# A change to a kernel

A Trainium2 kernel in raw Bass. Each change is traced through the code before it is run; then its result is given, and at the end why.

## The inputs

From the reference program:

~~~python
kernel_name = 'mk_prb_d1_jaxref_r8_34a4c9'
_drawn_inputs = setup_inputs
def setup_inputs(seed: int=0):
    np.random.seed(seed)
    _w = jnp.asarray
    def _L0_attn_setup():
        import jax, jax.numpy as jnp
        import numpy as np
        NUM_HEADS = 16
        HEAD_SIZE = 128
        def _alibi_mask(seq_len: int, num_heads: int) -> jnp.ndarray:
            if num_heads <= 8:
                slopes = jnp.asarray([1.0 / 2.0 ** i for i in range(num_heads)], dtype=jnp.float32)
            else:
                slopes = jnp.asarray([1.0 / 2.0 ** (i / 2.0) for i in range(num_heads)], dtype=jnp.float32)
            i = jnp.arange(seq_len)[:, None]
            j = jnp.arange(seq_len)[None, :]
            base = jnp.where(j <= i, -(i - j).astype(jnp.float32), -jnp.inf)
            return slopes[:, None, None] * base
        key = jax.random.key(seed)
        ks = jax.random.split(key, 5)
        H = 256
        s = 0.02
        return {'x': jax.random.normal(ks[0], (2, 256, H), dtype=jnp.float32), 'qkv_w': jax.random.normal(ks[1], (H, 3 * NUM_HEADS * HEAD_SIZE), dtype=jnp.float32) * s, 'qkv_b': jax.random.normal(ks[2], (3 * NUM_HEADS * HEAD_SIZE,), dtype=jnp.float32) * s, 'out_w': jax.random.normal(ks[3], (NUM_HEADS * HEAD_SIZE, H), dtype=jnp.float32) * s, 'out_b': jax.random.normal(ks[4], (H,), dtype=jnp.float32) * s}
    _L0_attn_in = _L0_attn_setup()
    def _L0_ffn_setup():
        import jax, jax.numpy as jnp
        import numpy as np
        HIDDEN = 256
        INTER = 688
        LUT_SIZE = 16
        def _ghost_linear(x, idx, lut):
            w = lut[idx]
            return jnp.einsum('bsh,oh->bso', x, w)
        key = jax.random.key(seed)
        k_x, k_lut, k_g, k_u, k_d = jax.random.split(key, 5)
        x = jax.random.normal(k_x, (2, 512, HIDDEN), dtype=jnp.float32)
        lut = jax.random.normal(k_lut, (LUT_SIZE,), dtype=jnp.float32) * 0.02
        gate_idx = jax.random.randint(k_g, (INTER, HIDDEN), 0, LUT_SIZE, dtype=jnp.int32)
        up_idx = jax.random.randint(k_u, (INTER, HIDDEN), 0, LUT_SIZE, dtype=jnp.int32)
        down_idx = jax.random.randint(k_d, (HIDDEN, INTER), 0, LUT_SIZE, dtype=jnp.int32)
        return {'x': x, 'lut': lut, 'gate_idx': gate_idx, 'up_idx': up_idx, 'down_idx': down_idx}
    _L0_ffn_in = _L0_ffn_setup()
    _d = {'L0_attn_x': _L0_attn_in['x'], 'L0_attn_qkv_w': _L0_attn_in['qkv_w'], 'L0_attn_qkv_b': _L0_attn_in['qkv_b'], 'L0_attn_out_w': _L0_attn_in['out_w'], 'L0_attn_out_b': _L0_attn_in['out_b'], 'L0_ffn_lut': _L0_ffn_in['lut'], 'L0_ffn_gate_idx': _L0_ffn_in['gate_idx'], 'L0_ffn_up_idx': _L0_ffn_in['up_idx'], 'L0_ffn_down_idx': _L0_ffn_in['down_idx']}
    _x0 = _d['L0_attn_x']
    _d['L0_attn_x'] = jax.random.normal(jax.random.fold_in(jax.random.key(seed), 1), (1, 1024, 256), dtype=_x0.dtype)
    del _x0
    return _d
def setup_inputs(seed=0):
    import zlib
    import numpy as np
    out = dict(_drawn_inputs(seed))
    spreads = {}
    factors = {'L0_attn_qkv_b': 2.88, 'L0_attn_out_b': 2.934}
    for name, (base, spread) in spreads.items():
        noise = np.random.default_rng([zlib.crc32(name.encode()), seed]).standard_normal(out[name].shape)
        drawn = base * np.exp(spread * noise) if base else spread * noise
        out[name] = jnp.asarray(drawn.astype(out[name].dtype))
    for name, factor in factors.items():
        out[name] = (out[name] * factor).astype(out[name].dtype)
    return out
~~~

## The kernel

This version passes the check below. Parts that the changes do not touch are left out, as marked.

~~~python
from contextlib import ExitStack
import concourse.bass as bass
from concourse import mybir
ALU = mybir.AluOpType
ACT = mybir.ActivationFunctionType
F32 = mybir.dt.float32
F32R = mybir.dt.float32r
I32 = mybir.dt.int32
U8 = mybir.dt.uint8
P = 128
S, HID, HEADS, D = 1024, 256, 16, 128
INTER, LUT = 688, 16
EPS = 1e-5
KT = HID // P
NT = S // P
HALF = 512
PAIRS = HEADS // 2
FT = -(-INTER // P)
MASKED = -1.0e38
LAG = 2
GROUPS = [-(-(i + 1) // 4) for i in range(NT)]
GROUPS_BEFORE = [sum(GROUPS[:i]) for i in range(NT + 1)]
HEAD_GROUPS = GROUPS_BEFORE[NT]
SLOT_W = [(i + 5) * P for i in range(4)]
SLOT_AT = [sum(SLOT_W[:i]) for i in range(4)]
PT_TIGHT, PT_ROW = 384, HALF
PT_HALF0 = 3 * PT_TIGHT + HALF
PT_WIDE = 2 * PT_HALF0
PT_COLS = PT_WIDE + 4 * PT_ROW
PIECE = 4 * P
PIECES = FT + FT * HID // PIECE
WF = PIECES * PIECE
LUT_PIECE = WF // NT
def pt_at(half, j):
    if half == 0:
        return PT_HALF0 + j * PT_TIGHT
    return PT_WIDE + j * PT_ROW if j < 4 else (j - 4) * PT_TIGHT
def pt_from(half, j):
    return min(max(0, j - 4 * half) * P, 2 * P)
UNITS = [
    (("_out0", 0), ("q1", 0), ("_out1", 1), ("k1", 1), ("nq0", 2), ("nk0", 2), ("_pv1", 3),
     ("v0", 4), ("v1", 4), ("_out2", 5), ("v2", 5), ("pv0", 6), ("v3", 6), ("_out3", 7)),
    (("q1", 0), ("k1", 1), ("_pv1", 3), ("nq0", 5), ("pv0", 6), ("nk0", 6)),
]
FIRST, STEADY, LAST = "first", "steady", "last"
def units_of(kind, p):
    return [(name, step) for name, step in UNITS[p]
            if not (kind == FIRST and p == 0 and name[0] == "_") and not (kind == LAST and p == 1 and name[0] == "n")]
def is_split(name):
    return "out" not in name
def counted(kind, only):
    return [(p, name) for p in range(2) for name, _ in units_of(kind, p) if only(name)]
def number(n, kind, p, name, only=lambda name: True):
    here = counted(kind, only).index((p, name)) + 1
    per = len(counted(STEADY, only))
    return n * per + 2 + here - (0 if kind == FIRST else per - len(counted(FIRST, only)))
def bank_of(kind, p, name):
    return (number(0 if kind == FIRST else 2, kind, p, name) - 1) % 2
def block_ffn(nc, x, w_qk, w_v, w_o, b_qkv, b_out, lut, idx, out):
    with ExitStack() as ctx:
        def sb(name, shape, dt=F32):
            return ctx.enter_context(nc.sbuf_tensor(name, shape, dt))
        def sem(name):
            return ctx.enter_context(nc.semaphore(name))
        acc = sb("acc", [P, NT, HID])
# ... lines 66 to 71 left out
        qk_raw = sb("qk_raw", [P, KT, 2 * D])
        qk_w = [sb(f"qk_w_{s}", [P, 2, KT, 2 * D], F32R) for s in ("hi", "lo")]
        v_raw = sb("v_raw", [P, KT, 2 * D])
# ... lines 75 to 78 left out
        alibi = sb("alibi", [P, 2, S])
        codes = sb("codes", [P, WF], U8)
        w_ffn = sb("w_ffn", [P, WF])
        term = sb("term", [P, 2, LUT_PIECE])
        ident = sb("ident", [P, P])
        bias = sb("bias", [P, HEADS, 3])
        bias_now = sb("bias_now", [P, 2, 3])
        table = sb("table", [P, LUT])
        entry = sb("entry", [P, LUT])
        slope = sb("slope", [P, HEADS])
        pad = sb("pad", [P, 4 * NT])
        neg_max = sb("neg_max", [P, 2 * NT])
        row_sum = sb("row_sum", [P, 2 * NT])
        inv_sum = sb("inv_sum", [P, 2 * NT])
# ... lines 93 to 95 left out
        ps_s = ctx.enter_context(nc.psum_tensor("ps_s", [P, 2, S], F32))
        ps_t = ctx.enter_context(nc.psum_tensor("ps_t", [P, 2, HALF], F32))
        ps_u = ctx.enter_context(nc.psum_tensor("ps_u", [P, 2, HALF], F32))
        x_landed, bias_landed, small_landed = [sem("x0_landed"), sem("x1_landed")], sem("bias_landed"), sem("small_landed")
        idx_landed, qk_landed = sem("idx_landed"), sem("qk_landed")
        v_landed, o_landed, stored = sem("v_landed"), sem("o_landed"), sem("stored")
        xn_turned, scores_done, p_turned = sem("xn_turned"), sem("scores_done"), sem("p_turned")
        unit_done, gate_up_done, down_done = sem("unit_done"), sem("gate_up_done"), sem("down_done")
        root_done, xn_hi, exp_done, p_hi = sem("root_done"), sem("xn_hi"), sem("exp_done"), sem("p_hi")
        unit_hi, qk_w_hi, v_w_hi, o_w_hi = sem("unit_hi"), sem("qk_w_hi"), sem("v_w_hi"), sem("o_w_hi")
        ffn_w_hi, silu_done, h_hi_done = sem("ffn_w_hi"), sem("silu_done"), sem("h_hi_done")
        ln_step, xn_ready, xn_lo = sem("ln_step"), sem("xn_ready"), sem("xn_lo")
        bias_ready = sem("bias_ready")
        cleared, codes_ready, alibi_ready = sem("cleared"), sem("codes_ready"), sem("alibi_ready")
        scores_masked, inv_ready, p_lo = sem("scores_masked"), sem("inv_ready"), sem("p_lo")
        unit_used, term_ready = sem("unit_used"), sem("term_ready")
        h_ready, h_lo_done, out_ready = sem("h_ready"), sem("h_lo_done"), sem("out_ready")
        iota_done, made, normed, term_added = sem("iota_done"), sem("made"), sem("normed"), sem("term_added")
        qk_w_lo, v_w_lo, o_w_lo, ffn_w_lo = sem("qk_w_lo"), sem("v_w_lo"), sem("o_w_lo"), sem("ffn_w_lo")
        block = ctx.enter_context(nc.Block())
        xn = work[:, 0:NT * HID].rearrange("p (t h) -> p t h", t=NT)
        def slot(i, width=None):
            at = SLOT_AT[i % 4]
            return work[:, at:at + (width or (i + 1) * P)]
        def turned(i, g):
            return range(4 * g, min(4 * g + 4, i + 1))
        def p_rows(part, i, g):
            half, js = i // 4, turned(i, g)
            at, step = pt_at(half, js[0]), (PT_ROW if half and g == 0 else PT_TIGHT)
            q = (i % 4) * P
            if step == PT_ROW:
                rows = p_t[part][:, at:at + 4 * step].rearrange("p (j q) -> p j q", q=step)
                return rows[:, 0:len(js), q:q + P]
            rows = p_t[part][:, at + q:at + q + len(js) * step].rearrange("p (j q) -> p j q", q=step)
            return rows[:, :, 0:P]
        def tile_no(n, p, i):
            return n * (2 * NT) + p * NT + i
        def groups_to(n, p, i):
            if i < 0:
                return n * (2 * HEAD_GROUPS) + (p - 1) * HEAD_GROUPS + GROUPS_BEFORE[i + NT + 1]
            return n * (2 * HEAD_GROUPS) + p * HEAD_GROUPS + GROUPS_BEFORE[i + 1]
        def lagged(kind, p, i):
            if i >= LAG:
                return i - LAG
            return None if kind == FIRST and p == 0 else i - LAG + NT
        def parity_of(p, name):
            return 1 - p if name[0] in "n_" else p
        def unit_place(part, p, name):
            pr, c = parity_of(p, name), int(name[-1])
            if "q" in name or "k" in name:
                return qk[part][:, pr, int("k" in name), c * HALF:(c + 1) * HALF]
            if "pv" in name:
                return ctx_t[part][:, pr, c * HALF:(c + 1) * HALF]
            return v[part][:, 2 * c:2 * c + 2, :].rearrange("p t d -> p (t d)")
        def unit_bias(p, name):
            if "pv" not in name and "v" in name:
                return None
            which = 2 if "pv" in name else int("k" in name)
            return bias_now[:, parity_of(p, name), which:which + 1]
        def column(tensor, n, p):
            if isinstance(n, int):
                return tensor[:, 2 * n + p:2 * n + p + 1]
            return tensor[:, bass.ds(2 * n + p, 1)]
        def ffn_w(part, at, width=P):
            return p_t[part][:, at:at + width]
        def h_tile(part, u):
            if u < 8:
                return qk[part][:, :, :, :].rearrange("p a b s -> p (a b s)")[:, u * HALF:(u + 1) * HALF]
            return v[part][:, :, :].rearrange("p t d -> p (t d)")[:, (u - 8) * HALF:(u - 7) * HALF]
        def all_pairs(engine, pair):
            pair(0, FIRST)
            with engine.Fori(1, PAIRS - 1) as n:
                pair(n, STEADY)
            pair(PAIRS - 1, LAST)
        @block.sync
        def _(sp):
            x_t = x.rearrange("(t p) h -> p t h", p=P)
            for c in range(2):
                sp.dma_start(acc[:, 4 * c:4 * c + 4, :], x_t[:, 4 * c:4 * c + 4, :]).then_inc(x_landed[c], 16)
            sp.dma_start(qk_raw[:, :, :], w_qk[0]).then_inc(qk_landed, 16)
            sp.dma_start(bias[:, :, :], b_qkv).then_inc(bias_landed, 16)
            sp.dma_start(v_raw[:, :, :], w_v[0]).then_inc(v_landed, 16)
            sp.dma_start(table[:, :], lut.partition_broadcast(P)).then_inc(small_landed, 16)
            sp.dma_start(term[:, 0, 0:HID], b_out.partition_broadcast(P)).then_inc(small_landed, 16)
            sp.dma_start(w_ffn[:, :].bitcast(I32), idx).then_inc(idx_landed, 16)
            sp.dma_start(o_raw[:, :, :], w_o[0]).then_inc(o_landed, 16)
            for h in (1, 2):
                sp.wait_ge(qk_w_hi, h)
                sp.wait_ge(qk_w_lo, h)
                sp.dma_start(qk_raw[:, :, :], w_qk[h]).then_inc(qk_landed, 16)
            sp.wait_ge(v_w_hi, 1)
            sp.wait_ge(v_w_lo, 1)
            sp.dma_start(v_raw[:, :, :], w_v[1]).then_inc(v_landed, 16)
            def refill(n, to_the_end):
                sp.wait_ge(qk_w_hi, n * 2 + 3)
                sp.wait_ge(qk_w_lo, n * 2 + 3)
                sp.dma_start(qk_raw[:, :, :], w_qk[n * 2 + 3]).then_inc(qk_landed, 16)
                sp.wait_ge(o_w_hi, n + 1)
                sp.wait_ge(o_w_lo, n + 1)
                sp.dma_start(o_raw[:, :, :], w_o[n + 1]).then_inc(o_landed, 16)
                if to_the_end:
                    return
                sp.wait_ge(qk_w_hi, n * 2 + 4)
                sp.wait_ge(qk_w_lo, n * 2 + 4)
                sp.dma_start(qk_raw[:, :, :], w_qk[n * 2 + 4]).then_inc(qk_landed, 16)
                sp.wait_ge(v_w_hi, n + 2)
                sp.wait_ge(v_w_lo, n + 2)
                sp.dma_start(v_raw[:, :, :], w_v[n + 2]).then_inc(v_landed, 16)
            with sp.Fori(0, PAIRS - 2) as n:
                refill(n, False)
            refill(PAIRS - 2, True)
# ... lines 207 to 212 left out
        def _(pe):
            def three(out, lhs, rhs, first, last):
                pe.matmul(out, lhs[0], rhs[0], start=first, stop=False)
                pe.matmul(out, lhs[0], rhs[1], start=False, stop=False)
                return pe.matmul(out, lhs[1], rhs[0], start=False, stop=last)
            def both(tensor, *where):
                return [t[where] for t in tensor]
            def free_bank(no):
                if isinstance(no, int) and no <= 2:
                    return
                pe.wait_ge(unit_used, no - 2)
            def project(bank, which, pr, c):
                for kk in range(KT):
                    last = three(ps_u[:, bank, :],
                                 both(qk_w, slice(None), pr, kk, slice(which * D, which * D + D)),
                                 both(xn_t, slice(None), kk, slice(c * HALF, c * HALF + HALF)),
                                 kk == 0, kk == KT - 1)
                last.then_inc(unit_done, 1)
            def values(bank, c):
                for t in (2 * c, 2 * c + 1):
                    for kk in range(KT):
                        last = three(ps_u[:, bank, (t % 2) * 2 * D:(t % 2 + 1) * 2 * D],
                                     both(xn_t, slice(None), kk, slice(t * P, t * P + P)),
                                     both(v_w, slice(None), kk, slice(None)),
                                     kk == 0, kk == KT - 1)
                last.then_inc(unit_done, 1)
            def context(bank, pr, c):
                tiles = 4 * c + 4
                for j in range(tiles):
                    q, at = pt_from(c, j), pt_at(c, j)
                    last = three(ps_u[:, bank, q:HALF],
                                 both(v, slice(None), j, slice(pr * D, pr * D + D)),
                                 both(p_t, slice(None), slice(at + q, at + HALF)),
                                 j == 0, j == tiles - 1)
                last.then_inc(unit_done, 1)
            def project_out(bank, c):
                for t in (2 * c, 2 * c + 1):
                    for pr in range(2):
                        last = three(ps_u[:, bank, (t % 2) * HID:(t % 2 + 1) * HID],
                                     both(ctx_t, slice(None), pr, slice(t * P, t * P + P)),
                                     both(o_w, slice(None), pr, slice(None)),
                                     pr == 0, pr == 1)
                last.then_inc(unit_done, 1)
            def unit(n, kind, p, name):
                bank, c = bank_of(kind, p, name), int(name[-1])
                free_bank(number(n, kind, p, name))
                if "q" in name or "k" in name:
                    if name in ("q1", "nq0"):
                        head = 2 * n + p + (name[0] == "n")
                        pe.wait_ge(qk_w_hi, head + 1)
                        pe.wait_ge(qk_w_lo, head + 1)
                    if name == "q1" and kind == FIRST and p == 0:
                        pe.wait_ge(xn_lo, 4)
                    project(bank, int("k" in name), parity_of(p, name), c)
                elif "pv" in name:
                    pe.wait_ge(p_lo, groups_to(n, p, 3 if c == 0 else -1))
                    if p == 0 and c == 0:
                        pe.wait_ge(unit_used, number(n, kind, 0, "v1"))
                    if p == 1 and c == 1:
                        pe.wait_ge(unit_used, number(n, kind, 0, "v3"))
                    context(bank, parity_of(p, name), c)
                elif "v" in name:
                    if c == 0:
                        pe.wait_ge(v_w_hi, n + 1)
                        pe.wait_ge(v_w_lo, n + 1)
                    values(bank, c)
                else:
                    if c == 0:
                        pe.wait_ge(o_w_hi, n)
                        pe.wait_ge(o_w_lo, n)
                        pe.wait_ge(unit_used, number(n, kind, 0, "_out0") - 2)
                    if c == 2:
                        pe.wait_ge(unit_used, number(n, kind, 0, "_pv1"))
                    project_out(bank, c)
            def scores(n, kind, p, i):
                if not (kind == FIRST and p == 0 and i < 2):
                    pe.wait_ge(scores_masked, tile_no(n, p, i) - 1)
                if i in (0, 4):
                    if i == 4:
                        pe.wait_ge(unit_used, number(n, kind, p, "k1"))
                    elif p == 1:
                        pe.wait_ge(unit_used, number(n, kind, 0, "nk0"))
                    elif kind == FIRST:
                        pe.wait_ge(unit_used, 2)
                        pe.wait_ge(xn_lo, 4)
                    else:
                        pe.wait_ge(unit_used, number(n, kind, 0, "_out0") - 1)
                width = (i + 1) * P
                for at in range(0, width, HALF):
                    to = max(min(width, at + HALF), at + 2 * P)
                    last = three(ps_s[:, i % 2, at:to],
                                 both(qk, slice(None), p, 0, slice(i * P, i * P + P)),
                                 both(qk, slice(None), p, 1, slice(at, to)), True, True)
                last.then_inc(scores_done, 1)
            def turn(n, p, i, back):
                pe.wait_ge(normed, tile_no(n, p, i - NT if back else i) + 1)
                for g in range(GROUPS[i]):
                    room = (GROUPS_BEFORE[i] + g) % 2
                    no = groups_to(n, p, i - NT - 1 if back else i - 1) + g + 1
                    if not (isinstance(no, int) and no <= 2):
                        pe.wait_ge(p_lo, no - 2)
                    for b, j in enumerate(turned(i, g)):
                        last = pe.transpose(ps_t[:, room, b * P:(b + 1) * P],
                                            slot(i)[:, j * P:(j + 1) * P], ident[:, :])
                    last.then_inc(p_turned, 1)
# ... lines 318 to 330 left out
            def pair(n, kind):
                for p in range(2):
                    for i in range(NT):
                        scores(n, kind, p, i)
                        for name, step in units_of(kind, p):
                            if step == i:
                                unit(n, kind, p, name)
                        t = lagged(kind, p, i)
                        if t is not None:
                            turn(n, p, t, i < LAG)
            all_pairs(pe, pair)
            total = number(PAIRS - 1, LAST, 1, "pv0")
            pe.wait_ge(o_w_hi, PAIRS)
            pe.wait_ge(o_w_lo, PAIRS)
            pe.wait_ge(unit_used, total)
            project_out(total % 2, 0)
            turn(PAIRS, 0, NT - 2, True)
            free_bank(total + 2)
            project_out((total + 1) % 2, 1)
            turn(PAIRS, 0, NT - 1, True)
            pe.wait_ge(p_lo, groups_to(PAIRS, 0, -1))
            free_bank(total + 3)
            context((total + 2) % 2, 1, 1)
            pe.wait_ge(unit_used, total + 3)
            project_out((total + 3) % 2, 2)
            free_bank(total + 5)
# ... lines 357 to 389 left out
        def _(act):
# ... lines 391 to 399 left out
            def hi_of(n, p, name, bank, no):
                act.wait_ge(unit_done, no)
                b = unit_bias(p, name)
                if b is None:
                    act.activation(unit_place(0, p, name), ps_u[:, bank, :], ACT.Copy).then_inc(unit_hi, 1)
                else:
                    act.activation(unit_place(0, p, name), ps_u[:, bank, :], ACT.Identity,
                                   bias=b).then_inc(unit_hi, 1)
# ... lines 408 to 414 left out
            def exp(n, p, i):
                act.wait_ge(scores_masked, tile_no(n, p, i) + 1)
                col = p * NT + i
                act.activation(slot(i), slot(i), ACT.Exp, bias=neg_max[:, col:col + 1], scale=-1.0,
                               accum_out=row_sum[:, col:col + 1]).then_inc(exp_done, 1)
            def p_hi_of(n, p, i, back):
                for g in range(GROUPS[i]):
                    room = (GROUPS_BEFORE[i] + g) % 2
                    act.wait_ge(p_turned, groups_to(n, p, i - NT - 1 if back else i - 1) + g + 1)
                    act.activation(p_rows(0, i, g),
                                   ps_t[:, room, 0:len(turned(i, g)) * P].rearrange("p (j q) -> p j q", q=P),
                                   ACT.Copy).then_inc(p_hi, 1)
            act.wait_ge(cleared, 2)
            def pair(n, kind):
                for p in range(2):
                    for i in range(NT):
                        if i == 2 and not (kind == LAST and p == 1):
                            act.wait_ge(bias_ready, 4 * n + 2 * p + 2)
                        if i == 6:
                            act.wait_ge(bias_ready, 4 * n + 2 * p + 1)
                        todo = [name for name, step in units_of(kind, p) if step == i and is_split(name)]
                        if todo and "pv" not in todo[0]:
                            name = todo.pop(0)
                            hi_of(n, p, name, bank_of(kind, p, name), number(n, kind, p, name))
                        exp(n, p, i)
                        for name in todo:
                            hi_of(n, p, name, bank_of(kind, p, name), number(n, kind, p, name))
                        t = lagged(kind, p, i)
                        if t is not None:
                            p_hi_of(n, p, t, i < LAG)
                        if i == 4 and kind != LAST:
                            act.wait_ge(qk_landed, n * 32 + (p + 3) * 16)
                            act.wait_ge(unit_done, number(n, kind, p, "k1"))
                            act.activation(qk_w[0][:, p, :, :], qk_raw[:, :, :], ACT.Copy).then_inc(qk_w_hi, 1)
                        if i == 5 and p == 1 and kind != LAST:
                            act.wait_ge(v_landed, n * 16 + 32)
                            act.wait_ge(unit_done, number(n, kind, 0, "v3"))
                            act.activation(v_w[0][:, :, :], v_raw[:, :, :], ACT.Copy).then_inc(v_w_hi, 1)
                        if i == 2 and p == 1:
                            act.wait_ge(o_landed, n * 16 + 16)
                            if kind != FIRST:
                                act.wait_ge(unit_done, number(n, kind, 0, "_out3"))
                            act.activation(o_w[0][:, :, :], o_raw[:, :, :], ACT.Copy).then_inc(o_w_hi, 1)
            all_pairs(act, pair)
            total = number(PAIRS - 1, LAST, 1, "pv0")
            p_hi_of(PAIRS, 0, NT - 2, True)
            p_hi_of(PAIRS, 0, NT - 1, True)
            hi_of(PAIRS, 0, "_pv1", (total + 2) % 2, total + 3)
            def ffn_w_hi_of(piece):
                at = piece * PIECE
                act.activation(ffn_w(0, at, PIECE), w_ffn[:, at:at + PIECE], ACT.Copy).then_inc(ffn_w_hi, 1)
# ... lines 466 to 480 left out
        def _(dve):
# ... lines 482 to 517 left out
            def lo_of(n, p, name, bank, no):
                dve.wait_ge(unit_hi, no)
                b, hi = unit_bias(p, name), unit_place(0, p, name).bitcast(F32)
                if b is None:
                    dve.tensor_tensor(unit_place(1, p, name), ps_u[:, bank, :], hi,
                                      ALU.subtract).then_inc(unit_used, 1)
                else:
                    dve.scalar_tensor_tensor(unit_place(1, p, name), ps_u[:, bank, :], b, hi,
                                             ALU.add, ALU.subtract).then_inc(unit_used, 1)
            def next_bias(n, p, parity, which):
                at = slice(2 * n + p, 2 * n + p + 1) if isinstance(n, int) else bass.ds(2 * n + p, 1)
                dve.tensor_copy(bias_now[:, parity, which],
                                bias[:, at, which].rearrange("p a b -> p (a b)")).then_inc(bias_ready, 1)
            def make_alibi(n, p, parity):
                dve.tensor_scalar(alibi[:, parity, :], distance[:, :], column(slope, n, p), None,
                                  ALU.mult).then_inc(alibi_ready, 1)
# ... lines 534 to 539 left out
            lo_of(0, 0, "k0", 1, 2)
            dve.wait_ge(small_landed, 32)
            for t in range(NT):
                last = dve.tensor_tensor(acc[:, t, :], acc[:, t, :], term[:, 0, 0:HID], ALU.add)
            last.then_inc(cleared, 1)
            dve.wait_ge(idx_landed, 16)
            dve.tensor_copy(codes[:, :], w_ffn[:, :].bitcast(I32)).then_inc(codes_ready, 1)
            dve.wait_ge(codes_ready, 1)
            dve.memset(w_ffn[:, :], 0.0).then_inc(cleared, 1)
            dve.wait_ge(cleared, 4)
            def mask(n, kind, p, i):
                dve.wait_ge(scores_done, tile_no(n, p, i) + 1)
                if i == 0:
                    dve.wait_ge(alibi_ready, 2 * n + p + 1)
                if not (kind == FIRST and p == 0 and i < 4):
                    dve.wait_ge(p_turned, groups_to(n, p, i - 4))
                width, col = (i + 1) * P, p * NT + i
                dve.memset(pad[:, col:col + 1], 0.0)
                dve.tensor_tensor_reduce(slot(i), ps_s[:, i % 2, 0:width], alibi[:, p, S - width:S],
                                         -1.0, 3.0e38, ALU.add, ALU.min,
                                         neg_max[:, col:col + 1]).then_inc(scores_masked, 1)
            def p_lo_of(n, p, i, back):
                for g in range(GROUPS[i]):
                    room = (GROUPS_BEFORE[i] + g) % 2
                    dve.wait_ge(p_hi, groups_to(n, p, i - NT - 1 if back else i - 1) + g + 1)
                    dve.tensor_tensor(p_rows(1, i, g),
                                      ps_t[:, room, 0:len(turned(i, g)) * P].rearrange("p (j q) -> p j q", q=P),
                                      p_rows(0, i, g).bitcast(F32), ALU.subtract).then_inc(p_lo, 1)
            def add_out(c, bank, no):
                dve.wait_ge(unit_done, no)
                dve.wait_ge(unit_used, no - 1)
                rows = acc[:, 2 * c:2 * c + 2, :].rearrange("p t h -> p (t h)")
                dve.tensor_tensor(rows, ps_u[:, bank, :], rows, ALU.add).then_inc(unit_used, 1)
            def pair(n, kind):
                for p in range(2):
                    for i in range(NT):
                        mask(n, kind, p, i)
                        if i == 1 and not (kind == LAST and p == 1):
                            next_bias(n, p + 1, 1 - p, slice(0, 2))
                        if i == 2 and not (kind == LAST and p == 1):
                            dve.wait_ge(bias_ready, 4 * n + 2 * p + 2)
                        if i == 5 and not (kind == LAST and p == 1):
                            next_bias(n, p + 1, 1 - p, slice(2, 3))
                        if i == 6:
                            dve.wait_ge(bias_ready, 4 * n + 2 * p + 1)
                        for name, step in units_of(kind, p):
                            if step != i:
                                continue
                            if is_split(name):
                                lo_of(n, p, name, bank_of(kind, p, name), number(n, kind, p, name, is_split))
                            else:
                                add_out(int(name[-1]), bank_of(kind, p, name), number(n, kind, p, name))
                        dve.wait_ge(exp_done, tile_no(n, p, i) + 1)
                        col = p * NT + i
                        dve.reciprocal(inv_sum[:, col:col + 1], row_sum[:, col:col + 1]).then_inc(inv_ready, 1)
                        t = lagged(kind, p, i)
                        if t is not None:
                            p_lo_of(n, p, t, i < LAG)
                        piece = slice(i * LUT_PIECE, (i + 1) * LUT_PIECE)
                        if not (kind == FIRST and p == 0 and i < 2):
                            dve.wait_ge(term_added, tile_no(n, p, i) - 1)
                        dve.tensor_scalar(term[:, i % 2, :], codes[:, piece], column(entry, n, p),
                                          column(table, n, p), ALU.is_equal, ALU.mult).then_inc(term_ready, 1)
                        if i == 5 and not (kind == LAST and p == 1):
                            make_alibi(n, p + 1, 1 - p)
            all_pairs(dve, pair)
            total = number(PAIRS - 1, LAST, 1, "pv0")
            splits = number(PAIRS - 1, LAST, 1, "pv0", is_split)
            add_out(0, total % 2, total + 1)
            p_lo_of(PAIRS, 0, NT - 2, True)
            add_out(1, (total + 1) % 2, total + 2)
            p_lo_of(PAIRS, 0, NT - 1, True)
# ... lines 612 to 629 left out
        def _(pool):
# ... lines 631 to 643 left out
            def qk_lo(no, parity):
                pool.wait_ge(qk_w_hi, no)
                pool.tensor_tensor(qk_w[1][:, parity, :, :], qk_raw[:, :, :], qk_w[0][:, parity, :, :].bitcast(F32),
                                   ALU.subtract).then_inc(qk_w_lo, 1)
            def v_lo(no):
                pool.wait_ge(v_w_hi, no)
                pool.tensor_tensor(v_w[1][:, :, :], v_raw[:, :, :], v_w[0][:, :, :].bitcast(F32),
                                   ALU.subtract).then_inc(v_w_lo, 1)
            qk_lo(1, 0)
            v_lo(1)
            qk_lo(2, 1)
            pool.wait_ge(cleared, 4)
            def pair(n, kind):
                for p in range(2):
                    for i in range(NT):
                        col = p * NT + i
                        pool.wait_ge(inv_ready, tile_no(n, p, i) + 1)
                        pool.tensor_tensor(pad[:, 2 * NT + col:2 * NT + col + 1], entry[:, 0:1], entry[:, 0:1], ALU.add)
                        pool.tensor_scalar(slot(i), slot(i), inv_sum[:, col:col + 1], 1.0, ALU.mult,
                                           ALU.mult).then_inc(normed, 1)
                        if i == 4 and kind != LAST:
                            qk_lo(2 * n + p + 3, p)
                        if i == 5 and p == 1 and kind != LAST:
                            v_lo(n + 2)
                        if i == 2 and p == 1:
                            pool.wait_ge(o_w_hi, n + 1)
                            pool.tensor_tensor(o_w[1][:, :, :], o_raw[:, :, :], o_w[0][:, :, :].bitcast(F32),
                                               ALU.subtract).then_inc(o_w_lo, 1)
                        pool.wait_ge(term_ready, tile_no(n, p, i) + 1)
                        if not (kind == FIRST and p == 0):
                            pool.wait_ge(term_added, tile_no(n, p, i) - NT + 1)
                        piece = w_ffn[:, i * LUT_PIECE:(i + 1) * LUT_PIECE]
                        pool.tensor_tensor(piece, piece, term[:, i % 2, :], ALU.add).then_inc(term_added, 1)
            all_pairs(pool, pair)
            for piece in range(PIECES):
                at = piece * PIECE
                pool.wait_ge(ffn_w_hi, piece + 1)
                pool.tensor_tensor(ffn_w(1, at, PIECE), w_ffn[:, at:at + PIECE],
                                   ffn_w(0, at, PIECE).bitcast(F32), ALU.subtract).then_inc(ffn_w_lo, 1)
def kernel(**inputs):
# ... lines 684 to 686 left out
    def heads(w, per):
        return w.reshape(KT, P, HEADS // per, per * D).transpose(2, 1, 0, 3)
    w = np.asarray(inputs["L0_attn_qkv_w"]).reshape(HID, 3, HEADS * D)
    w_qk = np.concatenate([heads(w[:, 0], 1), heads(w[:, 1], 1)], axis=3)
    w_v = heads(w[:, 2], 2)
    w_o = np.asarray(inputs["L0_attn_out_w"]).reshape(PAIRS, 2, D, HID).transpose(0, 2, 1, 3)
    b_qkv = np.asarray(inputs["L0_attn_qkv_b"]).reshape(3, HEADS, D).transpose(2, 1, 0)
    pad = ((0, FT * P - INTER), (0, 0))
# ... lines 695 to 706 left out
    args = [nc.dram_tensor(name, a.shape, mybir.dt.from_np(a.dtype), kind="ExternalInput").ap()
            for name, a in arrays.items()]
    out = nc.dram_tensor("out", (S, HID), F32, kind="ExternalOutput").ap()
# ... lines 710 to 713 left out
~~~

## The check

Each version is built for the chip and then run in the instruction-level simulator with its race detector on. The run must end, and the outputs must be finite and agree with the reference within bounds. A version can fail by a data race, a semaphore race, a deadlock, NaN or inf, wrong values, a read of memory that it has not written, or a refusal by the build. The simulator fills memory that was never written with NaN and refuses most reads of bytes that still belong to an earlier tile.

## Change 1, to the kernel above

~~~diff
--- before.py
+++ after.py
@@ -17,7 +17,7 @@
 PAIRS = HEADS // 2
 FT = -(-INTER // P)
 MASKED = -1.0e38
-LAG = 2
+LAG = 3
 GROUPS = [-(-(i + 1) // 4) for i in range(NT)]
 GROUPS_BEFORE = [sum(GROUPS[:i]) for i in range(NT + 1)]
 HEAD_GROUPS = GROUPS_BEFORE[NT]
@@ -38,14 +38,16 @@
 def pt_from(half, j):
     return min(max(0, j - 4 * half) * P, 2 * P)
 UNITS = [
-    (("_out0", 0), ("q1", 0), ("_out1", 1), ("k1", 1), ("nq0", 2), ("nk0", 2), ("_pv1", 3),
-     ("v0", 4), ("v1", 4), ("_out2", 5), ("v2", 5), ("pv0", 6), ("v3", 6), ("_out3", 7)),
-    (("q1", 0), ("k1", 1), ("_pv1", 3), ("nq0", 5), ("pv0", 6), ("nk0", 6)),
+    (("q1", 0), ("k1", 1), ("_out0", 2), ("_out1", 3), ("_pv1-", 3), ("_pv1", 4), ("nq0", 5),
+     ("v0", 5), ("v1", 6), ("v2", 6), ("nk0", 7), ("pv0", 7), ("v3", 7)),
+    (("_out2", 0), ("q1", 0), ("k1", 1), ("_out3", 2), ("_pv1-", 3), ("_pv1", 4), ("nq0", 5), ("nk0", 6),
+     ("pv0", 7)),
 ]
 FIRST, STEADY, LAST = "first", "steady", "last"
-def units_of(kind, p):
-    return [(name, step) for name, step in UNITS[p]
-            if not (kind == FIRST and p == 0 and name[0] == "_") and not (kind == LAST and p == 1 and name[0] == "n")]
+def units_of(kind, p, begun=False):
+    return [(name, step) for name, step in UNITS[p] if (begun or name[-1] != "-")
+            and not (kind == FIRST and (name[:4] == "_out" or p == 0 and name[0] == "_"))
+            and not (kind == LAST and p == 1 and name[0] == "n")]
 def is_split(name):
     return "out" not in name
 def counted(kind, only):
@@ -79,7 +81,7 @@
         alibi = sb("alibi", [P, 2, S])
         codes = sb("codes", [P, WF], U8)
         w_ffn = sb("w_ffn", [P, WF])
-        term = sb("term", [P, 2, LUT_PIECE])
+        term = sb("term", [P, 2 * LUT_PIECE])
         ident = sb("ident", [P, P])
         bias = sb("bias", [P, HEADS, 3])
         bias_now = sb("bias_now", [P, 2, 3])
@@ -176,7 +178,7 @@
             sp.dma_start(bias[:, :, :], b_qkv).then_inc(bias_landed, 16)
             sp.dma_start(v_raw[:, :, :], w_v[0]).then_inc(v_landed, 16)
             sp.dma_start(table[:, :], lut.partition_broadcast(P)).then_inc(small_landed, 16)
-            sp.dma_start(term[:, 0, 0:HID], b_out.partition_broadcast(P)).then_inc(small_landed, 16)
+            sp.dma_start(term[:, 0:HID], b_out.partition_broadcast(P)).then_inc(small_landed, 16)
             sp.dma_start(w_ffn[:, :].bitcast(I32), idx).then_inc(idx_landed, 16)
             sp.dma_start(o_raw[:, :, :], w_o[0]).then_inc(o_landed, 16)
             for h in (1, 2):
@@ -190,17 +192,16 @@
                 sp.wait_ge(qk_w_hi, n * 2 + 3)
                 sp.wait_ge(qk_w_lo, n * 2 + 3)
                 sp.dma_start(qk_raw[:, :, :], w_qk[n * 2 + 3]).then_inc(qk_landed, 16)
+                if not to_the_end:
+                    sp.wait_ge(v_w_hi, n + 2)
+                    sp.wait_ge(v_w_lo, n + 2)
+                    sp.dma_start(v_raw[:, :, :], w_v[n + 2]).then_inc(v_landed, 16)
+                    sp.wait_ge(qk_w_hi, n * 2 + 4)
+                    sp.wait_ge(qk_w_lo, n * 2 + 4)
+                    sp.dma_start(qk_raw[:, :, :], w_qk[n * 2 + 4]).then_inc(qk_landed, 16)
                 sp.wait_ge(o_w_hi, n + 1)
                 sp.wait_ge(o_w_lo, n + 1)
                 sp.dma_start(o_raw[:, :, :], w_o[n + 1]).then_inc(o_landed, 16)
-                if to_the_end:
-                    return
-                sp.wait_ge(qk_w_hi, n * 2 + 4)
-                sp.wait_ge(qk_w_lo, n * 2 + 4)
-                sp.dma_start(qk_raw[:, :, :], w_qk[n * 2 + 4]).then_inc(qk_landed, 16)
-                sp.wait_ge(v_w_hi, n + 2)
-                sp.wait_ge(v_w_lo, n + 2)
-                sp.dma_start(v_raw[:, :, :], w_v[n + 2]).then_inc(v_landed, 16)
             with sp.Fori(0, PAIRS - 2) as n:
                 refill(n, False)
             refill(PAIRS - 2, True)
@@ -236,15 +237,16 @@
                                      both(v_w, slice(None), kk, slice(None)),
                                      kk == 0, kk == KT - 1)
                 last.then_inc(unit_done, 1)
-            def context(bank, pr, c):
+            def context(bank, pr, c, js):
                 tiles = 4 * c + 4
-                for j in range(tiles):
+                for j in js:
                     q, at = pt_from(c, j), pt_at(c, j)
                     last = three(ps_u[:, bank, q:HALF],
                                  both(v, slice(None), j, slice(pr * D, pr * D + D)),
                                  both(p_t, slice(None), slice(at + q, at + HALF)),
                                  j == 0, j == tiles - 1)
-                last.then_inc(unit_done, 1)
+                if j == tiles - 1:
+                    last.then_inc(unit_done, 1)
             def project_out(bank, c):
                 for t in (2 * c, 2 * c + 1):
                     for pr in range(2):
@@ -254,8 +256,10 @@
                                      pr == 0, pr == 1)
                 last.then_inc(unit_done, 1)
             def unit(n, kind, p, name):
+                begin, name = name[-1] == "-", name.rstrip("-")
                 bank, c = bank_of(kind, p, name), int(name[-1])
-                free_bank(number(n, kind, p, name))
+                if begin or name != "_pv1":
+                    free_bank(number(n, kind, p, name))
                 if "q" in name or "k" in name:
                     if name in ("q1", "nq0"):
                         head = 2 * n + p + (name[0] == "n")
@@ -270,7 +274,8 @@
                         pe.wait_ge(unit_used, number(n, kind, 0, "v1"))
                     if p == 1 and c == 1:
                         pe.wait_ge(unit_used, number(n, kind, 0, "v3"))
-                    context(bank, parity_of(p, name), c)
+                    js = range(4) if begin or c == 0 else range(4, NT)
+                    context(bank, parity_of(p, name), c, js)
                 elif "v" in name:
                     if c == 0:
                         pe.wait_ge(v_w_hi, n + 1)
@@ -280,7 +285,7 @@
                     if c == 0:
                         pe.wait_ge(o_w_hi, n)
                         pe.wait_ge(o_w_lo, n)
-                        pe.wait_ge(unit_used, number(n, kind, 0, "_out0") - 2)
+                        pe.wait_ge(unit_used, number(n - 1, STEADY, 1, "pv0"))
                     if c == 2:
                         pe.wait_ge(unit_used, number(n, kind, 0, "_pv1"))
                     project_out(bank, c)
@@ -296,7 +301,7 @@
                         pe.wait_ge(unit_used, 2)
                         pe.wait_ge(xn_lo, 4)
                     else:
-                        pe.wait_ge(unit_used, number(n, kind, 0, "_out0") - 1)
+                        pe.wait_ge(unit_used, number(n - 1, STEADY, 1, "nk0"))
                 width = (i + 1) * P
                 for at in range(0, width, HALF):
                     to = max(min(width, at + HALF), at + 2 * P)
@@ -332,17 +337,18 @@
                 for p in range(2):
                     for i in range(NT):
                         scores(n, kind, p, i)
-                        for name, step in units_of(kind, p):
-                            if step == i:
-                                unit(n, kind, p, name)
                         t = lagged(kind, p, i)
                         if t is not None:
                             turn(n, p, t, i < LAG)
+                        for name, step in units_of(kind, p, True):
+                            if step == i:
+                                unit(n, kind, p, name)
             all_pairs(pe, pair)
             total = number(PAIRS - 1, LAST, 1, "pv0")
             pe.wait_ge(o_w_hi, PAIRS)
             pe.wait_ge(o_w_lo, PAIRS)
             pe.wait_ge(unit_used, total)
+            turn(PAIRS, 0, NT - 3, True)
             project_out(total % 2, 0)
             turn(PAIRS, 0, NT - 2, True)
             free_bank(total + 2)
@@ -350,7 +356,7 @@
             turn(PAIRS, 0, NT - 1, True)
             pe.wait_ge(p_lo, groups_to(PAIRS, 0, -1))
             free_bank(total + 3)
-            context((total + 2) % 2, 1, 1)
+            context((total + 2) % 2, 1, 1, range(NT))
             pe.wait_ge(unit_used, total + 3)
             project_out((total + 3) % 2, 2)
             free_bank(total + 5)
@@ -432,31 +438,29 @@
                             act.wait_ge(bias_ready, 4 * n + 2 * p + 2)
                         if i == 6:
                             act.wait_ge(bias_ready, 4 * n + 2 * p + 1)
-                        todo = [name for name, step in units_of(kind, p) if step == i and is_split(name)]
-                        if todo and "pv" not in todo[0]:
-                            name = todo.pop(0)
-                            hi_of(n, p, name, bank_of(kind, p, name), number(n, kind, p, name))
-                        exp(n, p, i)
-                        for name in todo:
-                            hi_of(n, p, name, bank_of(kind, p, name), number(n, kind, p, name))
                         t = lagged(kind, p, i)
                         if t is not None:
                             p_hi_of(n, p, t, i < LAG)
+                        exp(n, p, i)
+                        for name, step in units_of(kind, p):
+                            if step == i and is_split(name):
+                                hi_of(n, p, name, bank_of(kind, p, name), number(n, kind, p, name))
                         if i == 4 and kind != LAST:
                             act.wait_ge(qk_landed, n * 32 + (p + 3) * 16)
                             act.wait_ge(unit_done, number(n, kind, p, "k1"))
                             act.activation(qk_w[0][:, p, :, :], qk_raw[:, :, :], ACT.Copy).then_inc(qk_w_hi, 1)
-                        if i == 5 and p == 1 and kind != LAST:
+                        if i == 2 and p == 1 and kind != LAST:
                             act.wait_ge(v_landed, n * 16 + 32)
                             act.wait_ge(unit_done, number(n, kind, 0, "v3"))
                             act.activation(v_w[0][:, :, :], v_raw[:, :, :], ACT.Copy).then_inc(v_w_hi, 1)
-                        if i == 2 and p == 1:
+                        if i == 5 and p == 1:
                             act.wait_ge(o_landed, n * 16 + 16)
                             if kind != FIRST:
-                                act.wait_ge(unit_done, number(n, kind, 0, "_out3"))
+                                act.wait_ge(unit_done, number(n, kind, 1, "_out3"))
                             act.activation(o_w[0][:, :, :], o_raw[:, :, :], ACT.Copy).then_inc(o_w_hi, 1)
             all_pairs(act, pair)
             total = number(PAIRS - 1, LAST, 1, "pv0")
+            p_hi_of(PAIRS, 0, NT - 3, True)
             p_hi_of(PAIRS, 0, NT - 2, True)
             p_hi_of(PAIRS, 0, NT - 1, True)
             hi_of(PAIRS, 0, "_pv1", (total + 2) % 2, total + 3)
@@ -540,7 +544,7 @@
             lo_of(0, 0, "k0", 1, 2)
             dve.wait_ge(small_landed, 32)
             for t in range(NT):
-                last = dve.tensor_tensor(acc[:, t, :], acc[:, t, :], term[:, 0, 0:HID], ALU.add)
+                last = dve.tensor_tensor(acc[:, t, :], acc[:, t, :], term[:, 0:HID], ALU.add)
             last.then_inc(cleared, 1)
             dve.wait_ge(idx_landed, 16)
             dve.tensor_copy(codes[:, :], w_ffn[:, :].bitcast(I32)).then_inc(codes_ready, 1)
@@ -558,6 +562,10 @@
                 dve.tensor_tensor_reduce(slot(i), ps_s[:, i % 2, 0:width], alibi[:, p, S - width:S],
                                          -1.0, 3.0e38, ALU.add, ALU.min,
                                          neg_max[:, col:col + 1]).then_inc(scores_masked, 1)
+            def invert(n, p, i):
+                dve.wait_ge(exp_done, tile_no(n, p, i) + 1)
+                col = (p * NT + i) % (2 * NT)
+                dve.reciprocal(inv_sum[:, col:col + 1], row_sum[:, col:col + 1]).then_inc(inv_ready, 1)
             def p_lo_of(n, p, i, back):
                 for g in range(GROUPS[i]):
                     room = (GROUPS_BEFORE[i] + g) % 2
@@ -574,11 +582,18 @@
                 for p in range(2):
                     for i in range(NT):
                         mask(n, kind, p, i)
+                        if not (kind == FIRST and p == 0 and i == 0):
+                            invert(n, p, i - 1)
+                        t = lagged(kind, p, i)
+                        if t is not None:
+                            p_lo_of(n, p, t, i < LAG)
                         if i == 1 and not (kind == LAST and p == 1):
                             next_bias(n, p + 1, 1 - p, slice(0, 2))
                         if i == 2 and not (kind == LAST and p == 1):
                             dve.wait_ge(bias_ready, 4 * n + 2 * p + 2)
                         if i == 5 and not (kind == LAST and p == 1):
+                            if not (kind == FIRST and p == 0):
+                                dve.wait_ge(unit_used, number(n, kind, p, "_pv1"))
                             next_bias(n, p + 1, 1 - p, slice(2, 3))
                         if i == 6:
                             dve.wait_ge(bias_ready, 4 * n + 2 * p + 1)
@@ -589,22 +604,19 @@
                                 lo_of(n, p, name, bank_of(kind, p, name), number(n, kind, p, name, is_split))
                             else:
                                 add_out(int(name[-1]), bank_of(kind, p, name), number(n, kind, p, name))
-                        dve.wait_ge(exp_done, tile_no(n, p, i) + 1)
-                        col = p * NT + i
-                        dve.reciprocal(inv_sum[:, col:col + 1], row_sum[:, col:col + 1]).then_inc(inv_ready, 1)
-                        t = lagged(kind, p, i)
-                        if t is not None:
-                            p_lo_of(n, p, t, i < LAG)
-                        piece = slice(i * LUT_PIECE, (i + 1) * LUT_PIECE)
-                        if not (kind == FIRST and p == 0 and i < 2):
-                            dve.wait_ge(term_added, tile_no(n, p, i) - 1)
-                        dve.tensor_scalar(term[:, i % 2, :], codes[:, piece], column(entry, n, p),
-                                          column(table, n, p), ALU.is_equal, ALU.mult).then_inc(term_ready, 1)
+                        if i % 2 == 0:
+                            piece = slice(i * LUT_PIECE, (i + 2) * LUT_PIECE)
+                            if not (kind == FIRST and p == 0 and i == 0):
+                                dve.wait_ge(term_added, tile_no(n, p, i))
+                            dve.tensor_scalar(term[:, :], codes[:, piece], column(entry, n, p),
+                                              column(table, n, p), ALU.is_equal, ALU.mult).then_inc(term_ready, 1)
                         if i == 5 and not (kind == LAST and p == 1):
                             make_alibi(n, p + 1, 1 - p)
             all_pairs(dve, pair)
             total = number(PAIRS - 1, LAST, 1, "pv0")
             splits = number(PAIRS - 1, LAST, 1, "pv0", is_split)
+            invert(PAIRS, 0, -1)
+            p_lo_of(PAIRS, 0, NT - 3, True)
             add_out(0, total % 2, total + 1)
             p_lo_of(PAIRS, 0, NT - 2, True)
             add_out(1, (total + 1) % 2, total + 2)
@@ -653,28 +665,34 @@
             v_lo(1)
             qk_lo(2, 1)
             pool.wait_ge(cleared, 4)
+            def norm(n, p, i):
+                pool.wait_ge(inv_ready, tile_no(n, p, i) + 1)
+                col = (p * NT + i) % (2 * NT)
+                pool.tensor_tensor(pad[:, 2 * NT + col:2 * NT + col + 1], entry[:, 0:1], entry[:, 0:1], ALU.add)
+                pool.tensor_scalar(slot(i % NT), slot(i % NT), inv_sum[:, col:col + 1], 1.0, ALU.mult,
+                                   ALU.mult).then_inc(normed, 1)
             def pair(n, kind):
                 for p in range(2):
                     for i in range(NT):
-                        col = p * NT + i
-                        pool.wait_ge(inv_ready, tile_no(n, p, i) + 1)
-                        pool.tensor_tensor(pad[:, 2 * NT + col:2 * NT + col + 1], entry[:, 0:1], entry[:, 0:1], ALU.add)
-                        pool.tensor_scalar(slot(i), slot(i), inv_sum[:, col:col + 1], 1.0, ALU.mult,
-                                           ALU.mult).then_inc(normed, 1)
+                        if not (kind == FIRST and p == 0 and i == 0):
+                            norm(n, p, i - 1)
                         if i == 4 and kind != LAST:
                             qk_lo(2 * n + p + 3, p)
-                        if i == 5 and p == 1 and kind != LAST:
+                        if i == 2 and p == 1 and kind != LAST:
                             v_lo(n + 2)
-                        if i == 2 and p == 1:
+                        if i == 5 and p == 1:
                             pool.wait_ge(o_w_hi, n + 1)
                             pool.tensor_tensor(o_w[1][:, :, :], o_raw[:, :, :], o_w[0][:, :, :].bitcast(F32),
                                                ALU.subtract).then_inc(o_w_lo, 1)
-                        pool.wait_ge(term_ready, tile_no(n, p, i) + 1)
+                        if i % 2 == 0:
+                            pool.wait_ge(term_ready, n * NT + p * (NT // 2) + i // 2 + 1)
                         if not (kind == FIRST and p == 0):
                             pool.wait_ge(term_added, tile_no(n, p, i) - NT + 1)
                         piece = w_ffn[:, i * LUT_PIECE:(i + 1) * LUT_PIECE]
-                        pool.tensor_tensor(piece, piece, term[:, i % 2, :], ALU.add).then_inc(term_added, 1)
+                        half = slice(i % 2 * LUT_PIECE, (i % 2 + 1) * LUT_PIECE)
+                        pool.tensor_tensor(piece, piece, term[:, half], ALU.add).then_inc(term_added, 1)
             all_pairs(pool, pair)
+            norm(PAIRS, 0, -1)
             for piece in range(PIECES):
                 at = piece * PIECE
                 pool.wait_ge(ffn_w_hi, piece + 1)
~~~

### Trace

1. Hunks in order.
- `LAG` 2→3: delays the turn of each tile, over `ps_t`, `p_t` and `work` slots.
- `UNITS`/`units_of`: new order, `_out2`/`_out3` move to head p=1, and a marker `_pv1-` is listed only when `begun`.
- `term` becomes flat, `[P, 1152]`; the `b_out` DMA and its reader follow.
- SP `refill`: v before the second qk, o last.
- `context` takes `js`; `_pv1` splits over steps 3 and 4.
- `_out0` and `scores(0)` waits use `number(n - 1, STEADY, 1, ...)`.
- PE, ACT and DVE place turn, `p_hi` and `p_lo` before units; tails gain tile NT-3.
- `v_w` refill moves to step 2, `o_w` to step 5.
- `invert` and `norm` run one step late; `next_bias` gains a wait; `term` is made two pieces at a time.

2. Numbering. STEADY has 12 units at p=0 (q1, k1, _out0, _out1, _pv1, nq0, v0, v1, v2, nk0, pv0, v3) and 8 at p=1, so 20, even, and `bank_of` with n=2 holds for every n. FIRST has 9+6=15: numbers 3..17. The first STEADY unit is 20+2+1-5=18. Split units: 16 per pair, 15 in FIRST, so the first of pair 1 is 16+2+1-1=18, following 17. LAST has 12+6 units, total = 140+2+18-5 = 155. `units_of` without `begun` drops `_pv1-`, so no count includes it.

3. Does `number(n - 1, STEADY, 1, "nk0")` hold when pair n-1 was FIRST? For n=1: 0+2+19-5=16. In FIRST, nk0 is the 14th unit: 2+14=16. pv0 gives 17 both ways. Both waits name the right increment.

4. Split accumulation. `_pv1-` runs j=0..3 with `start` at j=0, after `free_bank`; `_pv1` runs j=4..7 and increments at j=7. Between them PE issues only `scores(4)` (`ps_s`) and `turn(1)` (`ps_t`). Per the Trainium skill's PSUM page, a start clears has-written bits of its own bank and written quadrants only; the open `ps_u` bank is untouched. j=0 covers all 512 columns, so later partial columns accumulate. Both halves pass the p_lo wait; for p=1 both also wait for v3. The tail passes `range(NT)` and does increment.

5. Could `p_t` be overwritten under the split read? With LAG 3, step 3 writes tile 0 of the new head into half 0 (columns 1664..3327), while `_pv1-` reads columns from 3328. Half 1 is next written by tile 4 at step 7; ACT has already waited for `_pv1` through `hi_of` at step 4. Half 0's reader, pv0 at step 7 of the previous head, was waited for by ACT as well. pv0 needs tile 3, whose `p_lo` comes at DVE step 6. These intervals stay apart.

6. Slots. `mask(i)` waits p_turned through tile i-4; PE turns it at step i-1, before `scores(i)`. For i=0 that is tile 4, turned at step 7; for i=3 it is tile 7, turned at step 2. `norm(n,p,-1)` uses `slot(7)` and col 15 or 7; `invert` computes the same col and waits for `tile_no(n,p,0)` exps, exactly those through tile 7. The statistic columns repeat only after 16 tiles.

7. Deadlock, middle head. PE `turn(i-3)` needs `norm(i-3)`, Pool step i-2, needing `invert(i-3)` at DVE step i-2 and exp at ACT step i-3. Pool blocks after its norm: v_lo at step 2 needs ACT step 2, qk_lo at 4 needs ACT step 4, o at 5 needs ACT step 5. The norms held back (2, 4, 5) are first wanted at PE steps 5, 7 and 0 of the next head, so no ring forms. ACT now does `p_hi` before exp: it needs `turn(i-3)`, which needs only `p_lo` of tile i-4, DVE step i-1.
The tightest unit is v3 at step 7: its bank wait needs nk0 used in DVE step 7. DVE first needs `mask(7)`, `invert(6)` and `p_lo(4)`; PE has issued `scores(7)`, `turn(4)` and nk0 by then. v2 waits for v0 (step 5), pv0 for v2 (step 6), and p=1 nk0 for `_pv1` (step 4). All lie behind the waiter.

8. Scores operands. nk0 at p=0 step 7 is awaited by `scores(0)` of p=1; k1 is awaited at i=4. nq0's write to `qk[1-p]` half 0 comes after the previous head's scores, which ACT has passed through `scores_masked`.

9. Weights. At p=1 step 2 ACT waits `v_landed` n*16+32, w_v[n+1], and v3 done. v0 at the next p=0 step 5 waits n+1 for both parts. `o_w` is overwritten at p=1 step 5 after `number(n, kind, 1, "_out3")`, its last reader, step 2. SP waits now run in event order: qk p=0 step 4, v p=1 step 2, qk p=1 step 4, o p=1 step 5. w_qk[2n+3], needed at p=1 step 4, is loaded before SP waits on v. Indices top at w_v[7], w_qk[15], w_o[7]. Each landing is consumed before its successor is issued, so increments of two DMAs never mix.

10. `ctx_t` and `v`. `_out0`/`_out1` (steps 2, 3) read half 0 before pv0 at step 7 rewrites it. `_out2` at p=1 step 0 waits for p=0's `_pv1`; `_out3` at step 2 precedes p=1's `_pv1`, which rewrites `ctx_t[0]` half 1. v0 at step 5 overwrites `v` after `_pv1` finished at step 4. FIRST drops all four outs by `name[:4] == "_out"`.

11. `bias_now`. `next_bias(..., slice(2, 3))` at step 5 writes parity 1-p, the column `_pv1` reads at step 4. `lo_of` waited for ACT's read, and the added `unit_used >= _pv1` covers DVE's own. For columns 0:2 at step 1, the readers are the previous head's q1/k1, passed by unit_hi waits; `mask(0)` also follows PE's unit_used wait. pv0's bias is covered by the step-6 wait.

12. `term`. DVE at even i waits `term_added >= tile_no`, all earlier adds, then writes both halves. Pool waits n*8+p*4+i//2+1: four increments per head, last value 64. Odd i uses the half covered by the preceding wait. At i=6 the codes slice ends at 8*576=4608=WF. Could DVE step 6 waiting on Pool step 5 form a ring through `o_w`? Pool needs ACT step 5, which needs nq0 and `_out3` done, both issued without DVE step 6.

13. Tails. PE, ACT and DVE each add tile 5 before tiles 6 and 7; `groups_to(8,0,-4)` = 192-12+GROUPS_BEFORE[5]=186, so its groups are 187 and 188. `norm` and `invert` at (PAIRS,0,-1) feed tile 7. Banks total%2 onward still follow number 155. DVE and PE tail lines and any further use of `term` are left out; the printed totals they could use (155, 128 adds) are unchanged.

14. Weighing. No fault was found in counts, banks or waits. The riskiest new access is the open `_pv1` accumulation across `scores` and `turn`; `if begin or name != "_pv1": free_bank(...)` together with separate PSUM tensors closes it. The next risk is the `o_w` overwrite, closed by the `_out3` wait. The forecast is that the version passes; residual doubt lies in unprinted lines.

Verdict before the run: it passes the check (chance of passing: 84 in 100).

### Result

The version passed the check.

## Why change 1 passed

A near version failed with a data race:

~~~text
RaceCondition: Single-core race (core 0)
WRITE(bias_now) without proper synchronization with prior op READ(bias_now) which is DVE instruction #139, but this WRITE is only synchronized with DVE instructions through #136.
[cut]
~~~

From that version to this one:

~~~diff
--- before.py
+++ after.py
@@ -593,4 +593,6 @@
                             dve.wait_ge(bias_ready, 4 * n + 2 * p + 2)
                         if i == 5 and not (kind == LAST and p == 1):
+                            if not (kind == FIRST and p == 0):
+                                dve.wait_ge(unit_used, number(n, kind, p, "_pv1"))
                             next_bias(n, p + 1, 1 - p, slice(2, 3))
                         if i == 6:
~~~

The place most easily broken is `bias_now`. `_pv1` now runs at step 4, where `lo_of` reads column 2 of parity 1-p on DVE. At step 5 `next_bias(n, p + 1, 1 - p, slice(2, 3))` overwrites that column, also on DVE.

The near version lacks only `dve.wait_ge(unit_used, number(n, kind, p, "_pv1"))`. At step 5 its newest knowledge of DVE's own work comes through `invert`: `exp_done` for tile 4 proves `mask(4)` finished. After the `tensor_tensor_reduce` of `mask(4)` come the reciprocal, one `p_lo_of` group for tile 1, then the read by `_pv1`. That is three instructions on, which fits "through #136" against read #139; the message names no lines, so the pairing is likely.

`lo_of` increments `unit_used` on the reading instruction itself, so the added wait orders the write. In the earlier kernel `_pv1` ran at step 3, and the `exp_done` wait late in step 4 proved `mask(4)`, which follows that read.

The rule comes from the message: DVE program order alone does not order the pair. The Trainium skill warns similarly of a same-engine read-after-write without a semaphore; it measures no write-after-read case. What a chip does without the wait is not run.

The trace in hindsight. The forecast was right. Step 11 decided it: it named the column, its reader at step 4, and the added wait as covering DVE's own read. It did not work out why other waits fall short, and step 14 ranked the split accumulation and `o_w` above it.

Step 7 is false in "needs only `p_lo` of tile i-4": `turn` also waits on `normed` for its own tile, as that step's opening said; no ring follows. The other numbers recount correctly, among them 155, 186 and 4608.

Step 13 rested partly on left-out tail lines. The pass settles that doubt for the simulator, along with the split `_pv1` and the `term` pairing.

To carry over. When reads and overwrites on one engine move closer together in a software pipeline, find the last wait before the overwrite and name the newest instruction it proves complete. If that instruction precedes the read, and no earlier wait covers the read, a further wait is needed that proves the reader or a later compute instruction of that engine complete, directly or through another engine as `exp_done` did, or an explicit drain.
